# A change to a kernel

A Trainium2 kernel in raw Bass. Each change is traced through the code before it is run; then its result is given, and at the end why.

## The inputs

From the reference program:

~~~python
kernel_name = 'mk_adj_resnorm_d4_adj_r2_64a9f6'
~~~

The reference program's inputs, by name, type and shape:

~~~text
x: float32 [64, 128, 128]
adj: int32 [64, 128, 128]
nodemask: float32 [64, 128]
L0_gnn_W_fwd: float32 [128, 128]
L0_gnn_W_bwd: float32 [128, 128]
L0_gnn_W_loop: float32 [128, 128]
L0_gnn_Wg_fwd: float32 [128, 128]
L0_gnn_Wg_bwd: float32 [128, 128]
L0_gnn_Wg_loop: float32 [128, 128]
L0_gnn_b_fwd: float32 [39, 128]
L0_gnn_b_bwd: float32 [39, 128]
L0_gnn_b_loop: float32 [1, 128]
L0_gnn_bg_fwd: float32 [39, 128]
L0_gnn_bg_bwd: float32 [39, 128]
L0_gnn_bg_loop: float32 [1, 128]
L1_gnn_W: float32 [128, 128]
L1_gnn_a_1: float32 [128, 1]
L1_gnn_a_2: float32 [128, 1]
L1_gnn_a_12: float32 [128, 128]
L1_gnn_W_1: float32 [128, 128]
L1_gnn_W_2: float32 [128, 128]
L2_gnn_Wq: float32 [128, 128]
L2_gnn_bq: float32 [128]
L2_gnn_Wk: float32 [128, 128]
L2_gnn_bk: float32 [128]
L2_gnn_Wv: float32 [128, 128]
L2_gnn_bv: float32 [128]
L2_gnn_Wo: float32 [128, 128]
L2_gnn_bo: float32 [128]
L3_gnn_W: float32 [128, 128]
L3_gnn_a: float32 [32]
~~~

## The kernel

This version passes the check below. Parts that the changes do not touch are left out, as marked.

~~~python
from contextlib import ExitStack
import concourse.bass as bass
from concourse import mybir
F32 = mybir.dt.float32
BF16 = mybir.dt.bfloat16
I32 = mybir.dt.int32
ALU = mybir.AluOpType
ACT = mybir.ActivationFunctionType
AX = mybir.AxisListType
GRAPHS, N, D = 64, 128, 128
LAYERS = 4
G = 4
BATCHES = GRAPHS // G
W = G * D
HEADS = 8
HD = D // HEADS
HP = 32
HQ = 4
ALPHA = 0.2
EPS = 1e-5
MASKED = -1e30
LOWEST = -3e38
REL_LAST = 40
RELS = REL_LAST - 1
def need(eng, sem, value):
    if not isinstance(value, int) or value > 0:
        eng.wait_ge(sem, value)
def need_or(eng, sem, value, before, count):
    if isinstance(value, int) and value <= 0:
        eng.wait_ge(before, count)
    else:
        eng.wait_ge(sem, value)
AHEAD, BEHIND = 4, 14
LAP, EARLY = 6, 1
def graph(t):
    return 0 <= t < GRAPHS
def real(b):
    return not isinstance(b, int) or 0 <= b < BATCHES
def every_batch(eng, body, before=False, after=0):
    for b in range(-1 if before else 0, BATCHES + after):
        body(b, b % 2, b // 2)
def later_layers(layer1, layer2, layer3):
    for t in range(BATCHES + 1):
        layer1(t)
    for t in range(-4, 0):
        layer2(t)
    for t in range(3):
        layer1(BATCHES + 1 + t)
        layer2(t)
    two_layers(layer2, layer3)
def two_layers(layer2, layer3):
    for t in range(3, GRAPHS):
        layer2(t)
    for t in range(GRAPHS + BEHIND):
        layer2(GRAPHS + t)
        layer3(t)
def build(nc, t, out):
    ctx = ExitStack()
    with ctx:
        def sb(name, shape, dt=F32):
            return ctx.enter_context(nc.sbuf_tensor(name, shape, dt))
        sems = {}
        def sem(name):
            if name not in sems:
                sems[name] = ctx.enter_context(nc.semaphore(name))
            return sems[name]
        quad = ctx.enter_context(nc.psum_tensor("quad", [128, 2048], F32))
        pair = [quad[:, i * 1024:i * 1024 + 1024] for i in range(2)]
        pair += [ctx.enter_context(nc.psum_tensor(f"pair{i}", [128, 1024], F32))[:] for i in range(2, 4)]
        bank = [pair[i // 2][:, i % 2 * 512:i % 2 * 512 + 512] for i in range(8)]
        def cols(i, n=D):
            return slice(i * n, i * n + n)
        identf = sb("identf", [128, 128])
        identb = sb("identb", [128, 128], BF16)
        center = sb("center", [128, 128])
        headmask = sb("headmask", [128, HEADS])
        sel1 = sb("sel1", [128, HEADS * 128], BF16)
        sel2 = sb("sel2", [128, HEADS * 128], BF16)
        neghalf = sb("neghalf", [128, G])
        NAT = ["L0_gnn_W_loop", "L0_gnn_Wg_loop", "L1_gnn_W", "L1_gnn_a_12", "L2_gnn_Wq", "L2_gnn_Wk",
               "L2_gnn_Wv", "L2_gnn_Wo", "L3_gnn_W", "L0_gnn_W_fwd", "L0_gnn_Wg_fwd", "L0_gnn_W_bwd",
               "L0_gnn_Wg_bwd"]
        nat_all = sb("nat_all", [128, len(NAT) * 128])
        nat = {n: nat_all[:, cols(i)] for i, n in enumerate(NAT)}
        hg_w = {k: sb(f"hg_w_{k}", [128, 2 * D]) for k in ("loop", "fwd", "bwd")}
        hg_bias = sb("hg_bias", [128, 2 * D])
        bias_rest = sb("bias_rest", [128, 2 * D])
        bias_part = sb("bias_part", [128, 2 * D], BF16)
        bias3 = sb("bias3", [128, 4 * D], BF16)
        ones = sb("ones", [128, 128], BF16)
        minus_one = sb("minus_one", [128, 1])
        act_warm = sb("act_warm", [128, 1])
        a_cols = sb("a_cols", [128, 2])
        qk_bias = sb("qk_bias", [128, 4])
        evenodd = sb("evenodd", [128, 2])
        bk2 = sb("bk2", [128, 2])
        bvo = sb("bvo", [128, D])
        bo2 = sb("bo2", [128, D])
        bo_row = sb("bo_row", [128, D])
        a3_row = sb("a3_row", [128, 2 * HD])
        w12 = sb("w12", [128, 2 * D])
        w12c = sb("w12c", [128, 2 * D])
        w1T = sb("w1T", [128, 128])
        a12T = sb("a12T", [128, 128])
        a12w = sb("a12w", [128, 128])
        bil = sb("bil", [128, 128])
        wa1 = sb("wa1", [128, 128])
        gT = {k: sb(f"gT_{k}", [128, 128]) for k in ("loop", "fwd", "bwd")}
        qT_w = sb("qT_w", [128, 128])
        kT_w = sb("kT_w", [128, 128])
        vT_w = sb("vT_w", [128, 128])
        oT_w = sb("oT_w", [128, 128])
        a3_prod = sb("a3_prod", [128, 2 * D])
        a3_sum = sb("a3_sum", [128, 2 * HEADS])
        wh_w = sb("wh_w", [128, D + 2 * HEADS])
        X = sb("X", [128, GRAPHS * D])
        mask1 = sb("mask1", [128, GRAPHS * N], BF16)
        mask2 = sb("mask2", [128, GRAPHS * N], BF16)
        top = sb("top", [128, BATCHES])
        topmost = sb("topmost", [128, 1])
        toprow = sb("toprow", [1, 1])
        flag = sb("flag", [1, 1], I32)
        gx = sb("gx", [128, D])[:]
        xg = sb("xg", [128, D])
        xT = [sb(f"xT{s}", [128, W]) for s in range(2)]
        yb = [sb(f"yb{s}", [128, W]) for s in range(4)]
        bn = [sb(f"bn{s}", [128, G * 6]) for s in range(2)]
        mv = [sb(f"mv{s}", [128, G * 2]) for s in range(2)]
        rstd = [sb(f"rstd{s}", [128, G]) for s in range(2)]
        loopm = [sb(f"loopm{s}", [128, W]) for s in range(2)]
        hg = [sb(f"hg{s}", [128, 2 * W]) for s in range(2)]
        vals = [sb(f"vals{s}", [128, W]) for s in range(2)]
        work = [sb(f"work{s}", [128, 2 * W]) for s in range(2)]
        uT = [hg[s][:, 0:W] for s in range(2)]
        y2 = [hg[s][:, W:2 * W] for s in range(2)]
        small_t = vals
        lk = [work[s][:, 0:W] for s in range(2)]
        e1 = loopm
        pT1 = [work[s][:, W:2 * W] for s in range(2)]
        elu = [sb(f"elu{s}", [128, W]) for s in range(2)]
        xw1 = [sb(f"xw1{s}", [128, W]) for s in range(2)]
        z1 = [sb(f"z1{s}", [128, W]) for s in range(2)]
        nm1 = [sb(f"nm1{s}", [128, G]) for s in range(2)]
        den1 = [sb(f"den1{s}", [128, G]) for s in range(2)]
        rd1 = [sb(f"rd1{s}", [128, G]) for s in range(2)]
        y2x = [sb(f"y2x{s}", [128, G * (D + 1)]) for s in range(2)]
        qT = [uT[s] for s in range(2)]
        arena = sb("arena", [128, 16 * W])
        adj = arena[:].bitcast(I32)
        P2 = [arena[:, cols(i, 2 * W)] for i in range(3)]
        pT2 = [arena[:, cols(3 + i, 2 * W)] for i in range(2)]
        kk = [arena[:, cols(5 + i, 2 * W)] for i in range(2)]
        on = [arena[:, cols(14 + i, W)] for i in range(2)]
        onT = y2[0]
        RING3 = [work[0][:], work[1][:], P2[1], P2[2], P2[0]]
        t3 = kk
        vx = [sb(f"vx{s}", [128, G * HEADS * HP]) for s in range(2)]
        nmx2 = [sb(f"nmx2{i}", [128, HEADS]) for i in range(2)]
        rd3 = [sb(f"rd3{i}", [128, HEADS]) for i in range(2)]
        oT = [sb(f"oT{i}", [128, 2 * N]) for i in range(2)]
        eT = [sb(f"eT{s}", [128, W], BF16) for s in range(2)]
        ep = sb("ep", [128, G * 128], BF16)
        block = ctx.enter_context(nc.Block())
        def v3(ap, a):
            return ap.rearrange("p (a c) -> p a c", a=a)
        def x_of(b):
            return X[:, bass.ts(b, W)]
        def adj_of(b):
            return adj[:, bass.ts(b, W)]
        def heads_of(mask, b, g):
            return mask[:, bass.ts(G * b + g, N)].unsqueeze(1).broadcast_to([128, HQ, N])
        def terms_of(b):
            return mask1[:, bass.ts(b % 2, (G - 1) * HEADS * N)]
        def y_of(L, b):
            return yb[(b + 2) % 4 if L == 3 else b % 2]
        def z_of(g, n):
            return bank[6 + g // 2][:, g % 2 * (D + 1):g % 2 * (D + 1) + n]
        def first_k(b):
            return bank[1] if b < 0 else bank[7]
        def first_q(b):
            return bank[5] if b < 0 else bank[7]
        def rows_of(t):
            return RING3[t % 5]
        def pv_bank(g):
            return bank[6] if g < GRAPHS - 1 else bank[4]
        def proj(t):
            return bank[0] if t < 0 else bank[6]
        def out_bank(b):
            return bank[5] if b == BATCHES - 2 else bank[6]
        prep = []
        def add(dst, lhsT, rhs=None, after=-1):
            prep.append((dst, lhsT, rhs, after))
            return len(prep) - 1
# ... lines 194 to 216 left out
        def prep_bank(i):
            return bank[(1, 2, 6, 7)[i % 4]]
        def prep_copies(eng, copy, steps):
            for i in steps:
                dst = prep[i][0]
                eng.wait_ge(sem("prep_mm"), i + 1)
                copy(dst, prep_bank(i)[:, 0:dst.shape[-1]]).then_inc(sem("prep"), 1)
        def prep_pe(pe, steps):
            for i in steps:
                dst, lhsT, rhs, after = prep[i]
                need(pe, sem("prep"), max(after + 1, i - 3))
                o = prep_bank(i)[:, 0:dst.shape[-1]]
                if rhs is None:
                    last = nc.tensor.transpose(o, lhsT, identf[:])
                else:
                    last = nc.tensor.matmul(o, lhsT, rhs, start=True, stop=True)
                last.then_inc(sem("prep_mm"), 1)
            pe.wait_ge(sem("prep"), steps[-1] + 1)
# ... lines 235 to 240 left out
        rel = sb("rel", [128, 1])
        gmv, gbn, gln = mv[0][:, 0:2], bn[0][:, 0:6], vals[0][:, 2 * D:2 * D + 3]
        STEPS = GRAPHS * (RELS + 1)
        def read_flag(eng):
            eng.wait_ge(sem("flag_set"), 1)
            return eng.value_load(flag[0:1, 0:1], min_val=0, max_val=1)
        def if_general(eng, value, body):
            with eng.If(value > 0):
                eng.wait_ge(sem("L0_norm_done"), BATCHES)
                body(eng)
                eng.wait_ge(sem("G_again"), 16 * BATCHES)
        def general_steps(eng, step, bias=None):
            step(0, 0, True, 0)
            with eng.Fori(1, GRAPHS) as g:
                step(g, g, True, 0)
            with eng.Fori(0, RELS) as r:
                if bias:
                    bias(r)
                with eng.Fori(0, GRAPHS) as g:
                    step(GRAPHS * (r + 1) + g, g, False, r)
        def general_sync(sp, value):
            def body(sp):
                def bias(r):
                    sp.wait_ge(sem("G_hg"), GRAPHS * (r + 1))
                    for i, n in enumerate(("b_fwd", "bg_fwd", "b_bwd", "bg_bwd")):
                        src = t[f"L0_gnn_{n}"][bass.ds(r, 1), :].rearrange("a d -> (a d)").partition_broadcast(128)
                        sp.dma_start(gbias[:, cols(i)], src).then_inc(sem("G_bias"), 16)
                def load(i, g, loop, r):
                    need(sp, sem("G_sum"), i)
                    sp.dma_start(gx, t["x"][bass.ds(g, 1)].rearrange("g n d -> (g n) d")).then_inc(sem("G_x"), 16)
                    sp.dma_start(ga, t["adj"][bass.ds(g, 1)].rearrange("g n d -> (g n) d")).then_inc(sem("G_adj"), 16)
                general_steps(sp, load, bias)
                def again(g):
                    sp.wait_ge(sem("G_sum"), STEPS)
                    need(sp, sem("G_y"), g)
                    sp.dma_start(gx, t["x"][bass.ds(g, 1)].rearrange("g n d -> (g n) d")).then_inc(sem("G_x"), 16)
                    sp.wait_ge(sem("G_norm"), g + 1)
                    sp.dma_start(X[:, bass.ts(g, D)], xg[:]).then_inc(sem("G_kept"), 16)
# ... lines 279 to 285 left out
        def find_flag(dve):
            dve.wait_ge(sem("top_mm"), 1)
            nc.vector.tensor_reduce(toprow[:], bank[0][0:1, 0:128], AX.X, ALU.max).then_inc(sem("top_set"), 1)
            dve.wait_ge(sem("top_set"), 2)
            nc.vector.tensor_scalar(flag[:], toprow[:], 1.0, None, ALU.is_ge).then_inc(sem("flag_set"), 1)
        def general_dve(dve, value):
            def body(dve):
# ... lines 293 to 295 left out
                def bias(r):
                    dve.wait_ge(sem("G_onehot"), GRAPHS * (r + 1))
                    dve.wait_ge(sem("G_bias"), 64 * (r + 1))
                    nc.vector.tensor_scalar(rel[:], rel[:], 1.0, None, ALU.add).then_inc(sem("G_rel"), 1)
                def step(i, g, loop, r):
                    dve.wait_ge(sem("G_adj"), 16 * (i + 1))
# ... lines 302 to 304 left out
                    if not loop:
                        dve.wait_ge(sem("G_rel"), r + 3)
                        nc.vector.tensor_scalar(onehot[:, 0:N], bank[1][:, 0:N], rel[:], None, ALU.is_equal)
                    nc.vector.tensor_scalar(onehot[:, N:2 * N], gaf, rel[:], None, ALU.is_equal).then_inc(sem("G_onehot"), 1)
                    dve.wait_ge(sem("G_hg_mm"), i + 1)
                    if loop:
# ... lines 311 to 325 left out
                def norm(g):
# ... lines 327 to 331 left out
                    dve.wait_ge(sem("G_y"), g + 1)
                    nc.vector.bn_stats(gbn, yb[0][:, 0:D])
                    dve.drain()
                    nc.vector.bn_aggr(gmv, gbn)
                    dve.drain()
                    nc.vector.tensor_scalar(gln[:, 0:1], gmv[:, 0:1], -1.0, None, ALU.mult)
                    nc.vector.tensor_scalar(gln[:, 1:2], gmv[:, 1:2], EPS, None, ALU.add).then_inc(sem("G_stats"), 1)
                norm(0)
                with dve.Fori(1, GRAPHS) as g:
                    norm(g)
            if_general(dve, value, body)
        def masks_of_heads(dve):
            dve.wait_ge(sem("params"), sems["n_params"])
            dve.wait_ge(sem("pool_ready"), 1)
            nc.vector.tensor_reduce(evenodd[:], headmask[:].rearrange("p (a b) -> p b a", b=2), AX.X, ALU.add)\
              .then_inc(sem("kmask_set"), 1)
            dve.wait_ge(sem("kmask_set"), 1)
            nc.vector.tensor_scalar(bk2[:], evenodd[:], qk_bias[:, 1:2], None, ALU.mult).then_inc(sem("kmask_set"), 1)
        def late_weights(dve):
            dve.wait_ge(sem("prep"), bvo_at + 1)
            nc.vector.tensor_tensor(bo2[:], bvo[:], bo_row[:], ALU.add).then_inc(sem("bo_set"), 1)
            for half in range(2):
                nc.vector.tensor_tensor(v3(a3_prod[:, cols(half)], HEADS), v3(nat["L3_gnn_W"], HEADS),
                                        a3_row[:, cols(half, HD)].unsqueeze(1).broadcast_to([128, HEADS, HD]), ALU.mult)\
                  .then_inc(sem("dve_set"), 1)
            nc.vector.tensor_copy(wh_w[:, 0:D], nat["L3_gnn_W"])
            dve.wait_ge(sem("dve_set"), 5)
            nc.vector.tensor_reduce(a3_sum[:], v3(a3_prod[:], 2 * HEADS), AX.X, ALU.add).then_inc(sem("dve_set"), 1)
            dve.wait_ge(sem("dve_set"), 6)
            nc.vector.tensor_copy(wh_w[:, D:D + HEADS], a3_sum[:, HEADS:2 * HEADS])
            nc.vector.tensor_copy(wh_w[:, D + HEADS:], a3_sum[:, 0:HEADS])
        def general_act(act, value):
            def body(act):
                prep_copies(act, nc.scalar.copy, range(usual, len(prep)))
                def step(i, g, loop, r):
                    act.wait_ge(sem("G_hg"), i + 1)
                    gate = v3(ghg, 4)[:, 1:(2 if loop else 4):2, :]
                    nc.scalar.activation(gate, gate, ACT.Sigmoid).then_inc(sem("G_gate"), 1)
                general_steps(act, step)
            if_general(act, value, body)
        def general_pe(pe, value):
            def body(pe):
                prep_pe(pe, range(usual, len(prep)))
                def step(i, g, loop, r):
                    mm = nc.tensor.matmul
                    pe.wait_ge(sem("G_x"), 16 * (i + 1))
                    pe.wait_ge(sem("G_adjf"), i + 1)
                    nc.tensor.transpose(bank[0][:, 0:128], gx, identf[:])
                    nc.tensor.transpose(bank[1][:, 0:128], gaf, identf[:]).then_inc(sem("G_T_mm"), 1)
                    pe.wait_ge(sem("G_onehot"), i + 1)
                    if loop:
                        mm(bank[2][:, 0:2 * D], gxT, hg_w["loop"][:], start=True, stop=True).then_inc(sem("G_hg_mm"), 1)
                    else:
                        mm(bank[2][:, 0:2 * D], gxT, hg_w["fwd"][:], start=True, stop=True)
                        mm(bank[2][:, 2 * D:4 * D], gxT, hg_w["bwd"][:], start=True, stop=True).then_inc(sem("G_hg_mm"), 1)
                    pe.wait_ge(sem("G_vals"), i + 1)
                    if loop:
                        mm(bank[3][:, 0:D], onehot[:, N:2 * N], gvals[:, 0:D], start=True, stop=True).then_inc(sem("G_z_mm"), 1)
                    else:
                        mm(bank[3][:, 0:D], onehot[:, 0:N], gvals[:, 0:D], start=True, stop=False)
                        mm(bank[3][:, 0:D], onehot[:, N:2 * N], gvals[:, D:2 * D], start=False, stop=True).then_inc(sem("G_z_mm"), 1)
                general_steps(pe, step)
            if_general(pe, value, body)
        def general_pool(pool, value):
            def body(pool):
                def norm(g):
                    need(pool, sem("G_kept"), 16 * g)
                    pool.wait_ge(sem("G_stats"), g + 1)
                    nc.gpsimd.tensor_tensor(gln[:, 2:3], gln[:, 1:2], neghalf[:, 0:1], ALU.pow)
                    pool.drain()
                    nc.gpsimd.tensor_scalar(xg[:], yb[0][:, 0:D], gln[:, 0:1], gln[:, 2:3], ALU.add, ALU.mult)\
                      .then_inc(sem("G_norm"), 1)
                norm(0)
                with pool.Fori(1, GRAPHS) as g:
                    norm(g)
            if_general(pool, value, body)
        @block.sync
        def _(sp):
            for b in range(BATCHES):
                sp.dma_start(v3(x_of(b), G), t["x"][bass.ts(b, G)].rearrange("g n d -> n g d"))\
                  .then_inc(sem(f"x_loaded{b}"), 16)
                sp.dma_start(v3(adj_of(b), G), t["adj"][bass.ts(b, G)].rearrange("g n m -> n g m"))\
                  .then_inc(sem(f"adj_loaded{b}"), 16)
            general_sync(sp, read_flag(sp))
            sp.wait_ge(sem("pool_ready"), 1)
            sp.wait_ge(sem("L1_logits_mm"), BATCHES)
            for i in range(2 * (G - 1)):
                sp.dma_start(mask1[:, bass.ts(i, HEADS * N)], sel1[:]).then_inc(sem("L3_terms"), 16)
            sp.wait_ge(sem("L3_terms"), 32 * (G - 1))
            def terms(b):
                sp.wait_ge(sem("L3_eT"), b + 1)
                need(sp, sem("L3_s_mm"), G * (b - 1))
                for h in range(HEADS):
                    to = terms_of(b)[2 * HEADS + h:2 * HEADS + h + 65:32, :].rearrange("p (g c) -> p g c", g=G - 1)
                    sp.dma_start(to[:, :, cols(h)], eT[b % 2][h:h + 65:32, D:].rearrange("p (g c) -> p g c", g=G - 1))                      .then_inc(sem("L3_terms"), 16)
            for b in range(4):
                terms(b)
            for b in range(BATCHES):
                if real(b + 4):
                    terms(b + 4)
                sp.wait_ge(sem("L3_norm_done"), b + 1)
                sp.dma_start(out[bass.ts(b, G)].rearrange("g n d -> n g d"), v3(x_of(b), G)).then_inc(sem("stored"), 16)
            sp.wait_ge(sem("stored"), 16 * BATCHES)
        def norm_pow(pool, L, b, s, turn):
            pool.wait_ge(sem(f"L{L}_stats_done"), b + 1)
            nc.gpsimd.tensor_scalar(rstd[s][:], v3(mv[s][:], G)[:, :, 1], EPS, None, ALU.add)
            pool.drain()
            nc.gpsimd.tensor_tensor(rstd[s][:], rstd[s][:], neghalf[:], ALU.pow)
            pool.drain()
        def norm_scale(L, b, s, graphs):
            for g in graphs:
                last = nc.gpsimd.tensor_scalar(x_of(b)[:, cols(g)], y_of(L, b)[:, cols(g)], mv[s][:, 2 * g:2 * g + 1],
                                               rstd[s][:, g:g + 1], ALU.subtract, ALU.mult)
            if g == G - 1:
                last.then_inc(sem(f"L{L}_norm_done"), 1)
        def norm_pool(pool, L, b, s, turn):
            norm_pow(pool, L, b, s, turn)
            norm_scale(L, b, s, range(G))
        def y_slot_free(dve, L, b):
            if L == 3:
                if b in (2, 3):
                    dve.wait_ge(sem("L2_norm_done"), BATCHES - 3 + b)
                need(dve, sem("L3_norm_done"), b - 3)
            elif b < 2:
                if L > 0:
                    dve.wait_ge(sem(f"L{L - 1}_norm_done"), BATCHES - 1 + b)
            else:
                dve.wait_ge(sem(f"L{L}_norm_done"), b - 1)
        def stats_nodes(dve, L, b, s, graphs):
            dve.wait_ge(sem(f"L{L}_y_done"), b + 1)
            for g in graphs:
                nc.vector.bn_stats(bn[s][:, cols(g, 6)], y_of(L, b)[:, cols(g)])
        def stats_done(dve, L, s):
            dve.drain()
            for g in range(G):
                last = nc.vector.bn_aggr(mv[s][:, cols(g, 2)], bn[s][:, cols(g, 6)])
            last.then_inc(sem(f"L{L}_stats_done"), 1)
        def stats_dve(dve, L, b, s):
            stats_nodes(dve, L, b, s, range(G))
            stats_done(dve, L, s)
        @block.gpsimd
        def _(pool):
            nc.gpsimd.memset(bias_rest[:], 0.0)
            nc.gpsimd.memset(minus_one[:], -1.0)
            nc.gpsimd.memset(identf[:], 0.0).then_inc(sem("pool_set"), 1)
            steps = 1
            pool.wait_ge(sem("pool_set"), steps)
            def select(out_, pattern, base, op=ALU.not_equal, fill=1.0, step=1):
                nonlocal steps
                nc.gpsimd.affine_select(out=out_, in_=out_, compare_op=op, fill=fill, base=base,
                                        pattern=pattern, channel_multiplier=step).then_inc(sem("pool_set"), 1)
                steps += 1
                pool.wait_ge(sem("pool_set"), steps)
            select(identf[:], [[-1, 128]], 0)
            nc.gpsimd.memset(ones[:], 1.0)
            nc.gpsimd.tensor_copy(identb[:], identf[:]).then_inc(sem("ident"), 1)
            nc.gpsimd.memset(neghalf[:], -0.5)
            for s in range(2):
                nc.gpsimd.memset(v3(y2x[s][:], G)[:, :, D:D + 1], 1.0)
            nc.gpsimd.memset(center[:], 0.0)
            nc.gpsimd.memset(headmask[:], 1.0)
            nc.gpsimd.memset(sel1[:], 0.0)
            nc.gpsimd.memset(sel2[:], 0.0).then_inc(sem("pool_set"), 1)
            steps += 1
            pool.wait_ge(sem("pool_set"), steps)
            select(headmask[:], [[-HD, HEADS]], 0, ALU.is_ge, 0.0)
            select(headmask[:], [[HD, HEADS]], HD - 1, ALU.is_ge, 0.0, -1)
            for part in range(3):
                select(sel2[:].rearrange("p (h c) -> p h c", h=HEADS), [[-1, HEADS], [0, 128]], -32 * part)
                select(sel1[:].rearrange("p (h c) -> p h c", h=HEADS), [[-1, HEADS], [0, 128]], -32 * part - HEADS)
            select(center[:], [[0, 128]], 1 - D, fill=-1.0)
            select(center[:], [[-1, 128]], 0)
            select(center[:], [[1, 128]], 2 - 2 * D, fill=0.0)
            nc.gpsimd.memset(ep[:], 0.0).then_inc(sem("pool_set"), 1)
            pool.wait_ge(sem("pool_set"), steps + 1)
            nc.gpsimd.memset(ep[:].rearrange("p (g q c) -> p g q c", g=G, q=4)[:, :, 0:3, 2 * HEADS:3 * HEADS], 1.0)\
              .then_inc(sem("pool_ready"), 1)
            def layer0(b, s, turn):
                if b == BATCHES - 1:
                    value.append(read_flag(pool))
                norm_pool(pool, 0, b, s, turn)
            value = []
            every_batch(pool, layer0)
            general_pool(pool, value[0])
            def layer1(t):
                b = t - 4
                if real(b):
                    norm_pow(pool, 1, b, b % 2, b // 2)
                b = t - 1
                if real(b):
                    p = v3(lk[b % 2], G)
                    pool.wait_ge(sem("L1_max"), b + 1)
                    nc.gpsimd.tensor_tensor(p, p, nm1[b % 2][:].unsqueeze(2).broadcast_to([128, G, N]), ALU.add)\
                      .then_inc(sem("L1_less_max"), 1)
                b = t - 3
                if real(b):
                    pool.wait_ge(sem("L1_elu"), b + 1)
                    nc.gpsimd.tensor_tensor(yb[b % 2][:], elu[b % 2][:], x_of(b), ALU.add)\
                      .then_inc(sem("L1_y_done"), 1)
                b = t - 4
                if real(b):
                    norm_scale(1, b, b % 2, range(G))
            def layer2(t):
                if graph(t):
                    pool.wait_ge(sem("L2_max"), t + 1)
                    nc.gpsimd.tensor_tensor(v3(P2[t % 3], HEADS), v3(P2[t % 3], HEADS),
                                            nmx2[t % 2][:].unsqueeze(2).broadcast_to([128, HEADS, N]), ALU.add)\
                      .then_inc(sem("L2_less_max"), 1)
                b, j = t // G, t % G
                if j == 2 and real(b):
                    if b == 0:
                        pool.wait_ge(sem("bo_set"), 1)
                    pool.wait_ge(sem("L2_xT_mm"), b + 1)
                    x = v3(x_of(b), G)
                    nc.gpsimd.tensor_tensor(x, x, bo2[:].unsqueeze(1).broadcast_to([128, G, D]), ALU.add)\
                      .then_inc(sem("L2_x_bo"), 1)
                b, j = t // G - 3, t % G
                if j == 3 and real(b):
                    norm_pow(pool, 2, b, b % 2, b // 2)
                    norm_scale(2, b, b % 2, (0, 1))
                if j == 0 and real(b - 1):
                    norm_scale(2, b - 1, (b - 1) % 2, (2, 3))
            def layer3(t):
                if graph(t - 1):
                    pool.wait_ge(sem("L3_max"), t)
                    p = rows_of(t - 1)
                    nc.gpsimd.tensor_tensor(v3(p, HEADS), v3(p, HEADS),
                                            nmx2[(t - 1) % 2][:].unsqueeze(2).broadcast_to([128, HEADS, N]), ALU.subtract)\
                      .then_inc(sem("L3_less_max"), 1)
                b, j = t // G, t % G
                if j == 0 and real(b - 2):
                    pool.wait_ge(sem("L3_on"), G * (b - 1))
                    y = y_of(3, b - 2)
                    nc.gpsimd.tensor_tensor(y[:], y[:], x_of(b - 2), ALU.add).then_inc(sem("L3_y_done"), 1)
                if j == 3 and real(b - 2):
                    norm_pow(pool, 3, b - 2, b % 2, b // 2)
                    norm_scale(3, b - 2, b % 2, (0, 1))
                if j == 0 and real(b - 3):
                    norm_scale(3, b - 3, (b - 3) % 2, (2, 3))
            later_layers(layer1, layer2, layer3)
        @block.scalar
        def _(act):
            def row(ap, n):
                return ap.rearrange("a n -> (a n)").partition_broadcast(128) if len(ap.shape) == 2 else ap.partition_broadcast(128)
            def col(ap):
                return ap.rearrange("n a -> n a") if len(ap.shape) == 2 else ap.unsqueeze(1)
            act.dma_start(nat["L0_gnn_W_loop"], t["L0_gnn_W_loop"][:, :]).then_inc(sem("L0_params"), 16)
            act.dma_start(nat["L0_gnn_Wg_loop"], t["L0_gnn_Wg_loop"][:, :]).then_inc(sem("L0_params"), 16)
            act.wait_ge(sem("pool_set"), 1)
            for part in range(3):
                at = slice(32 * part, 32 * part + 1)
                for half, n in enumerate(("b_loop", "bg_loop")):
                    act.dma_start(bias_rest[at, cols(half)], t[f"L0_gnn_{n}"][:, :]).then_inc(sem("bias_loaded"), 16)
            nc.scalar.activation(act_warm[:], minus_one[:], ACT.Sigmoid)
            loads = [(nat[n], t[n][:, :]) for n in NAT[2:]]
            loads += [(a_cols[:, 0:1], col(t["L1_gnn_a_1"])), (a_cols[:, 1:2], col(t["L1_gnn_a_2"])),
                      (w12[:, 0:D], t["L1_gnn_W_1"][:, :]), (w12[:, D:2 * D], t["L1_gnn_W_2"][:, :]),
                      (qk_bias[:, 0:1], col(t["L2_gnn_bq"])), (qk_bias[:, 1:2], col(t["L2_gnn_bk"])),
                      (qk_bias[:, 3:4], col(t["L2_gnn_bv"])), (bo_row[:], row(t["L2_gnn_bo"], D)),
                      (a3_row[:], row(t["L3_gnn_a"], 2 * HD)),
                      (hg_bias[:, 0:D], row(t["L0_gnn_b_loop"], D)), (hg_bias[:, D:2 * D], row(t["L0_gnn_bg_loop"], D))]
            sems["n_params"] = 16 * len(loads)
            prep_copies(act, nc.scalar.copy, range(first))
# ... lines 595 to 663 left out
                    for i in range(2):
                        nc.scalar.copy(v3(y2x[s][:], G)[:, 2 * i:2 * i + 2, 0:D], v3(bank[3 + 2 * i], 2)[:, :, cols(1)])
                    for i in range(2):
                        last = nc.scalar.activation(v3(xw1[s][:, cols(i, 2 * D)], 2), v3(bank[3 + 2 * i], 2)[:, :, cols(0)],
                                                    ACT.Identity, bias=minus_one[:])
                    last.then_inc(sem("L1_xw"), 1)
            def slope(t):
                if graph(t):
                    act.wait_ge(sem("L3_s_mm"), t + 1)
                    need(act, sem("L3_max"), t - 1)
                    nc.scalar.activation(t3[t % 2], pair[t % 2], ACT.Relu, scale=ALPHA - 1.0).then_inc(sem("L3_scaled"), 1)
            def layer2(t):
                b, j = t // G, t % G
                if GRAPHS <= t < GRAPHS + EARLY:
                    slope(t - GRAPHS)
                if j == 1 and real(b + 1):
                    act.wait_ge(sem("L2_xT_mm"), b + 2)
                    need(act, sem("L2_v_mm"), b)
                    nc.scalar.copy(xT[(b + 1) % 2][:], proj(t - 1)).then_inc(sem("L2_xT"), 1)
                if t in (GRAPHS - 3, GRAPHS + 1):
                    first = t - GRAPHS + 3 >> 2
                    act.wait_ge(sem("L3_xT_mm"), first + 1)
                    nc.scalar.copy(xT[first][:], bank[6]).then_inc(sem("L3_xT"), 1)
                if t == GRAPHS - 1:
                    act.wait_ge(sem("L3_eT_mm"), 1)
                    nc.scalar.copy(eT[0][:], bank[7].bitcast(BF16)[:, 0:W]).then_inc(sem("L3_eT"), 1)
                if t == GRAPHS:
                    act.wait_ge(sem("L3_v_mm"), 1)
                    act.wait_ge(sem("L2_pv_mm"), GRAPHS - G)
                    nc.scalar.copy(vx[0][:].rearrange("p (a c) -> p a c", c=HP)[:, :, 0:HD],
                                   v3(bank[7], G * HEADS)).then_inc(sem("L3_v"), 1)
                if j == 1 and real(b):
                    act.wait_ge(sem("L2_v_mm"), b + 1)
                    need(act, sem("L2_pv_mm"), G * (b - 1))
                    nc.scalar.copy(vx[b % 2][:].rearrange("p (a c) -> p a c", c=HP)[:, :, 0:HD],
                                   v3(bank[7], G * HEADS)).then_inc(sem("L2_v"), 1)
                if j == 2 and real(b + 1):
                    act.wait_ge(sem("L2_k_mm"), b + 2)
                    need(act, sem("L2_s_mm"), G * b)
                    if b == -1:
                        act.wait_ge(sem("kmask_set"), 2)
                        act.wait_ge(sem("mask2_made"), BATCHES)
                    k = kk[(b + 1) % 2].rearrange("p (g e n) -> p e g n", g=G, e=2)
                    for e in range(2):
                        last = nc.scalar.activation(k[:, e], v3(first_k(b), G), ACT.Identity, bias=bk2[:, e:e + 1],
                                                    scale=evenodd[:, e:e + 1])
                    last.then_inc(sem("L2_k"), 1)
                if j == 3 and real(b + 1):
                    act.wait_ge(sem("L2_q_mm"), b + 2)
                    need(act, sem("L2_s_mm"), G * b)
                    nc.scalar.activation(qT[(b + 1) % 2], first_q(b), ACT.Identity, bias=qk_bias[:, 2:3],
                                         scale=HD ** -0.5).then_inc(sem("L2_q"), 1)
                if graph(t - 3):
                    act.wait_ge(sem("L2_pv_mm"), t - 2)
                    need(act, sem("L2_out_mm"), t - 4)
                    nc.scalar.copy(oT[(t - 3) % 2][:], pv_bank(t - 3)[:, 0:2 * N]).then_inc(sem("L2_oT"), 1)
                if graph(t - 1):
                    act.wait_ge(sem("L2_less_max"), t)
                    p = P2[(t - 1) % 3]
                    nc.scalar.activation(p, p, ACT.Exp).then_inc(sem("L2_exp"), 1)
                if graph(t - 2):
                    act.wait_ge(sem("L2_pT_mm"), t - 1)
                    need(act, sem("L2_pv_mm"), t - 3)
                    nc.scalar.copy(pT2[t % 2], pair[2]).then_inc(sem("L2_pT"), 1)
            def layer3(t):
                g = t - 5
                if graph(g):
                    act.wait_ge(sem("L3_pT_mm"), g + 1)
                    need(act, sem("L3_pv_mm"), g - 1)
                    nc.scalar.copy(pT2[g % 2], pair[2]).then_inc(sem("L3_pT"), 1)
                b, k = (t + AHEAD - 1) // G, (t + AHEAD - 1) % G
                if real(b) and b > 0:
                    if k == 0 and b > 1:
                        act.wait_ge(sem("L3_xT_mm"), b + 1)
                        need(act, sem("L3_v_mm"), b - 1)
                        nc.scalar.copy(xT[b % 2][:], bank[6]).then_inc(sem("L3_xT"), 1)
                if t >= EARLY:
                    slope(t)
                if graph(g):
                    act.wait_ge(sem("L3_pv_mm"), g + 1)
                    need(act, sem("L3_out_mm"), g - 1)
                    nc.scalar.copy(oT[g % 2][:], bank[7][:, 0:2 * N]).then_inc(sem("L3_oT"), 1)
                if k == 3 and real(b) and b > 0:
                    act.wait_ge(sem("L3_v_mm"), b + 1)
                    need(act, sem("L3_pv_mm"), G * (b - 1))
                    nc.scalar.copy(vx[b % 2][:].rearrange("p (a c) -> p a c", c=HP)[:, :, 0:HD],
                                   v3(bank[6], G * HEADS)).then_inc(sem("L3_v"), 1)
                if graph(t - 3):
                    act.wait_ge(sem("L3_less_max"), t - 2)
                    p = rows_of(t - 3)
                    nc.scalar.activation(p, p, ACT.Exp).then_inc(sem("L3_exp"), 1)
            later_layers(layer1, layer2, layer3)
        def split_e(dve, b, o):
            e = v3(o[:, 0:G * 2 * HEADS], G)
            dve.wait_ge(sem("L3_e_mm"), b + 1)
            need(dve, sem("L3_eT_mm"), b)
            for part in range(3):
                at = v3(ep[:], G)[:, :, 32 * part:32 * part + 2 * HEADS]
                need(dve, sem("L3_split"), 5 * b + 2 * part)
                nc.vector.tensor_copy(at, e).then_inc(sem("L3_split"), 1)
                if part < 2:
                    dve.wait_ge(sem("L3_split"), 5 * b + 2 * part + 1)
                    nc.vector.tensor_tensor(e, e, at, ALU.subtract).then_inc(sem("L3_split"), 1)
        @block.vector
        def _(dve):
            nc.vector.memset(bias3[:], 0.0).then_inc(sem("dve_set"), 1)
            dve.wait_ge(sem("dve_set"), 1)
            dve.wait_ge(sem("bias_loaded"), 96)
            for part in range(3):
                row = slice(32 * part, 32 * part + 1)
                nc.vector.tensor_copy(bias_part[:], bias_rest[:]).then_inc(sem("bias_split"), 1)
                dve.wait_ge(sem("bias_split"), 2 * part + 1)
                last = nc.vector.tensor_copy(v3(bias3[row, :], 2), bias_part[row, :].unsqueeze(1).broadcast_to([1, 2, 2 * D]))
                if part < 2:
                    last = nc.vector.tensor_tensor(bias_rest[:], bias_rest[:], bias_part[:], ALU.subtract)
                last.then_inc(sem("bias_split"), 1)
                if part < 2:
                    dve.wait_ge(sem("bias_split"), 2 * part + 2)
            for s in range(2):
                nc.vector.memset(vx[s][:], 0.0).then_inc(sem("dve_set"), 1)
            dve.wait_ge(sem("dve_set"), 3)
            for s in range(2):
                nc.vector.memset(vx[s][:].rearrange("p (a c) -> p a c", c=HP)[:, :, HD:HD + 1], 1.0)
            def layer0(b, s, turn):
                if real(b):
                    dve.wait_ge(sem(f"adj_loaded{b}"), 16)
                    need(dve, sem("L0_z_mm"), b - 1)
                    nc.vector.tensor_scalar(loopm[s][:], adj_of(b), 1.0, None, ALU.is_equal)
                    nc.vector.tensor_scalar(mask1[:, bass.ts(b, W)], adj_of(b), 0.0, MASKED, ALU.is_le, ALU.mult)
                    if b == BATCHES - 1:
                        dve.wait_ge(sem("L0_top"), BATCHES)
                        nc.vector.tensor_reduce(topmost[:], top[:], AX.X, ALU.max).then_inc(sem("top_set"), 1)
                    dve.wait_ge(sem("L0_gate"), b + 1)
                    for i in range(2):
                        last = nc.vector.tensor_tensor(v3(vals[s][:, cols(i, 2 * D)], 2), v3(bank[1 + 3 * s + i], 4)[:, 0:4:2, :],
                                                       v3(hg[s][:, cols(i, 2 * D)], 2), ALU.mult)
                    last.then_inc(sem("L0_vals"), 1)
                if real(b - 1):
                    dve.wait_ge(sem("L0_z_mm"), b)
                    y_slot_free(dve, 0, b - 1)
                    nc.vector.scalar_tensor_tensor(yb[1 - s][:], bank[3], 0.0, x_of(b - 1), ALU.max, ALU.add)\
                      .then_inc(sem("L0_y_done"), 1)
                    if b == BATCHES - 1:
                        find_flag(dve)
                    stats_dve(dve, 0, b - 1, 1 - s)
                if b == BATCHES - 1:
                    dve.wait_ge(sem("L0_hg_mm"), BATCHES)
                    for i in range(2):
                        nc.vector.memset(xT[i][96:128, :], 1.0).then_inc(sem("ones_row"), 1)
            every_batch(dve, layer0, after=1)
            general_dve(dve, read_flag(dve))
            masks_of_heads(dve)
            def layer1(t):
                if t == 1:
                    late_weights(dve)
                if real(t):
                    nc.vector.tensor_scalar(mask2[:, bass.ts(t, W)], adj_of(t), 0.0, MASKED, ALU.is_equal, ALU.mult)\
                      .then_inc(sem("mask2_made"), 1)
                b = t - 4
                if real(b):
                    stats_dve(dve, 1, b, b % 2)
                b = t - 1
                if real(b):
                    s = b % 2
                    dve.wait_ge(sem("L1_scaled"), b + 1)
                    need(dve, sem("L1_exp"), b - 1)
                    nc.vector.tensor_tensor(lk[s], bank[2], small_t[s][:], ALU.max).then_inc(sem("L1_leaky"), 1)
                    dve.wait_ge(sem("L1_leaky"), b + 1)
                    nc.vector.tensor_reduce(nm1[s][:], v3(lk[s], G), AX.X, ALU.max, negate=True).then_inc(sem("L1_max"), 1)
                b = t - 3
                if real(b):
                    s = b % 2
                    dve.wait_ge(sem("L1_elu_exp"), b + 1)
                    nc.vector.scalar_tensor_tensor(elu[s][:], z1[s][:], -1.0, elu[s][:], ALU.max, ALU.add)\
                      .then_inc(sem("L1_elu"), 1)
                b = t - 2
                if real(b):
                    s = b % 2
                    dve.wait_ge(sem("L1_z_mm"), b + 1)
                    nc.vector.reciprocal(rd1[s][:].rearrange("p (i g) -> p i g", i=2), v3(pair[3], 2)[:, :, D:2 * D + 2:D + 1])\
                      .then_inc(sem("L1_rden"), 1)
                    dve.wait_ge(sem("L1_rden"), b + 1)
                    for g in range(G):
                        last = nc.vector.scalar_tensor_tensor(z1[s][:, cols(g)], z_of(g, D), rd1[s][:, g:g + 1],
                                                              xw1[s][:, cols(g)], ALU.mult, ALU.add)
                    last.then_inc(sem("L1_z"), 1)
            def leaky_max(t):
                if graph(t):
                    p = rows_of(t)
                    if 2 <= t <= 4:
                        dve.wait_ge(sem("L2_pT_mm"), GRAPHS - 4 + t)
                    if t <= 1:
                        dve.wait_ge(sem("L2_less_max"), GRAPHS - 1 + t)
                    dve.wait_ge(sem("L3_scaled"), t + 1)
                    need(dve, sem("L3_pT_mm"), t - 4)
                    need(dve, sem("L3_less_max"), t - 1)
                    for h in range(HEADS):
                        last = nc.vector.tensor_tensor_reduce(p[:, cols(h)], pair[t % 2][:, cols(h)], t3[t % 2][:, cols(h)],
                                                              1.0, LOWEST, ALU.add, ALU.max, nmx2[t % 2][:, h:h + 1])
                    last.then_inc(sem("L3_max"), 1)
            def layer2(t):
                b, j = t // G, t % G
                if GRAPHS <= t < GRAPHS + EARLY:
                    leaky_max(t - GRAPHS)
                if t == GRAPHS + 2:
                    split_e(dve, 1, bank[6])
                if graph(t):
                    p = P2[t % 3].rearrange("p (s e n) -> p s e n", s=4, e=2)
                    s = quad[:].rearrange("p (s e n) -> p s e n", s=4, e=4)[:, :, 0:2]
                    dve.wait_ge(sem("L2_s_mm"), t + 1)
                    need(dve, sem("L2_pT_mm"), t - 2)
# ... lines 875 to 944 left out
            def transposes(dst, src, n):
                for i in range(n):
                    last = nc.tensor.transpose(dst[:, cols(i)], src[:, cols(i)], identf[:])
                return last
# ... lines 949 to 1039 left out
            def logit_terms(b, o):
                for i in range(G):
                    last = mm(o[:, cols(i, 2 * HEADS)], xT[b % 2][:, cols(i)], wh_w[:, D:], start=True, stop=True)
                last.then_inc(sem("L3_e_mm"), 1)
            def terms_back(b, o):
                pe.wait_ge(sem("L3_split"), 5 * (b + 1))
                for i in range(G):
                    last = nc.tensor.transpose(o.bitcast(BF16)[:, cols(i)], ep[:, cols(i)], identb[:])
                last.then_inc(sem("L3_eT_mm"), 1)
            def values(b, o):
                for i in range(G):
                    last = mm(o[:, cols(i)], xT[b % 2][:, cols(i)], wh_w[:, 0:D], start=True, stop=True)
                last.then_inc(sem("L3_v_mm"), 1)
            def back(b):
                if b < BATCHES - 2:
                    need(pe, sem("L2_oT"), G * (b + 2))
                elif b == BATCHES - 2:
                    pe.wait_ge(sem("L2_pT"), GRAPHS)
                else:
                    pe.wait_ge(sem("L3_v"), 2)
                pe.wait_ge(sem("L2_on"), G * (b + 1))
                transposes(out_bank(b), on[b % 2], G).then_inc(sem("L2_onT_mm"), 1)
            def project_out(b):
                pe.wait_ge(sem("L2_onT"), b + 1)
                for g in range(G):
                    last = mm(out_bank(b)[:, cols(g)], onT[:, cols(g)], oT_w[:], start=True, stop=True)
                last.then_inc(sem("L2_o_mm"), 1)
# ... lines 1067 to 1223 left out
def kernel(**inputs):
# ... lines 1225 to 1229 left out
    for name, value in inputs.items():
        a = np.ascontiguousarray(value)
        arrays[f"in_{name}"] = a
        handles[name] = nc.dram_tensor(f"in_{name}", a.shape, mybir.dt.from_np(a.dtype), kind="ExternalInput").ap()
    out = nc.dram_tensor("out", (GRAPHS, N, D), F32, kind="ExternalOutput").ap()
# ... lines 1235 to 1238 left out
~~~

## The check

Each version is built for the chip and then run in the instruction-level simulator with its race detector on. The run must end, and the outputs must be finite and agree with the reference within bounds. A version can fail by a data race, a semaphore race, a deadlock, NaN or inf, wrong values, a read of memory that it has not written, or a refusal by the build. The simulator fills memory that was never written with NaN and refuses most reads of bytes that still belong to an earlier tile.

## Change 1, to the kernel above

~~~diff
--- before.py
+++ after.py
@@ -77,6 +77,7 @@
         sel1 = sb("sel1", [128, HEADS * 128], BF16)
         sel2 = sb("sel2", [128, HEADS * 128], BF16)
         neghalf = sb("neghalf", [128, G])
+        eps4 = sb("eps4", [128, G])
         NAT = ["L0_gnn_W_loop", "L0_gnn_Wg_loop", "L1_gnn_W", "L1_gnn_a_12", "L2_gnn_Wq", "L2_gnn_Wk",
                "L2_gnn_Wv", "L2_gnn_Wo", "L3_gnn_W", "L0_gnn_W_fwd", "L0_gnn_Wg_fwd", "L0_gnn_W_bwd",
                "L0_gnn_Wg_bwd"]
@@ -434,8 +435,6 @@
             sp.wait_ge(sem("stored"), 16 * BATCHES)
         def norm_pow(pool, L, b, s, turn):
             pool.wait_ge(sem(f"L{L}_stats_done"), b + 1)
-            nc.gpsimd.tensor_scalar(rstd[s][:], v3(mv[s][:], G)[:, :, 1], EPS, None, ALU.add)
-            pool.drain()
             nc.gpsimd.tensor_tensor(rstd[s][:], rstd[s][:], neghalf[:], ALU.pow)
             pool.drain()
         def norm_scale(L, b, s, graphs):
@@ -464,8 +463,10 @@
         def stats_done(dve, L, s):
             dve.drain()
             for g in range(G):
-                last = nc.vector.bn_aggr(mv[s][:, cols(g, 2)], bn[s][:, cols(g, 6)])
-            last.then_inc(sem(f"L{L}_stats_done"), 1)
+                nc.vector.bn_aggr(mv[s][:, cols(g, 2)], bn[s][:, cols(g, 6)])
+            dve.drain()
+            m = v3(mv[s][:], G)
+            nc.vector.tensor_tensor(rstd[s][:], m[:, :, 1], eps4[:], ALU.add).then_inc(sem(f"L{L}_stats_done"), 1)
         def stats_dve(dve, L, b, s):
             stats_nodes(dve, L, b, s, range(G))
             stats_done(dve, L, s)
@@ -766,6 +767,7 @@
                     nc.vector.tensor_tensor(e, e, at, ALU.subtract).then_inc(sem("L3_split"), 1)
         @block.vector
         def _(dve):
+            nc.vector.memset(eps4[:], EPS)
             nc.vector.memset(bias3[:], 0.0).then_inc(sem("dve_set"), 1)
             dve.wait_ge(sem("dve_set"), 1)
             dve.wait_ge(sem("bias_loaded"), 96)
~~~

### Trace

1. The hunks, in order.
 - Hunk 1 adds the SBUF tensor `eps4`, [128, 4] F32, 16 bytes per partition.
 - Hunk 2 removes from `norm_pow` on Pool the add of EPS into `rstd[s]` and the drain after it. The `stats_done` wait and the in-place pow stay.
 - Hunk 3 has `stats_done` on DVE issue four `bn_aggr`, a second drain, then a `tensor_tensor` writing `rstd[s]` from column 1 of `mv[s]` and `eps4`. `L{L}_stats_done` now increments there.
 - Hunk 4 adds `nc.vector.memset(eps4[:], EPS)` as the first DVE instruction.

2. Space. The printed allocations add up to about: constants and weights 30,560 bytes, through `wh_w`; `X` and the two masks 65,536; flags, `gx` and `xg` 1,100; `xT` to `y2x` 53,664; `arena` 32,768; `vx` to `ep` 13,440; `rel` 4. That is 197,072 bytes before the change and 197,088 after it. Usable SBUF is about 208 KiB, or 212,992 bytes, so 16 more bytes fit. Any allocation in the left-out lines is not counted.

3. Is the new operand legal? `m = v3(mv[s][:], G)` is [128, 4, 2], and `m[:, :, 1]` is [128, 4] with step 2, offset 1, fp32. `eps4[:]` and `rstd[s][:]` are [128, 4]. All three are in SBUF from partition 0, so both inputs start in the same quadrant. The removed Pool line used the same view of `mv`, and column 1 of each pair is the variance. Nothing for the build to refuse.

4. Is `eps4` written before its first read? The memset is the first DVE instruction; the first read is in `stats_dve(dve, 0, 0, 0)`, issued at b = 1 of layer 0. The Trainium skill's Vector engine page warns that consecutive DVE instructions do not make a read-after-write safe. Between the two stand many instructions, semaphore waits and two explicit `dve.drain()`. The drains close it.

5. Does the add read finished `bn_aggr` results? The order is `bn_stats` x4, drain, `bn_aggr` x4, drain, add. The second drain empties the engine, so all four variances are written. The increment left `bn_aggr`, so does Pool still see the means? The add can only run after that drain, so its increment also covers `mv[s]`. Still one increment per batch: for b = 0, 1, 15 the waits want 1, 2, 16 and receive them.

6. Pool side. `pool.wait_ge(sem(f"L{L}_stats_done"), b + 1)` stands before the pow, so the DVE write of `rstd[s]` is ordered ahead of its read. The removed drain separated only the removed add from the pow; the drain after the pow still stands before `norm_scale`. Nothing else was ordered by the lost one.

7. New hazard: DVE now overwrites `rstd[s]`, formerly touched by Pool alone. Can DVE at batch b run over Pool's use for b-2?
 - Layer 0, b = 2, s = 0: DVE's write of y waits in `y_slot_free` on `L0_norm_done` >= 1, which the last `norm_scale` instruction of batch 0 raises, and stats follow that. For b = 15 it waits for 14, which covers batch 13. Batches 0 and 1 have no earlier user.
 - Layer 1, b = 2: stats wait for `L1_y_done` >= 3. Pool issues y for 2 at t = 5, after `norm_scale(1, 0, ...)` at t = 4; each Pool core takes its share of each instruction in order, and completion joins all eight cores. Every core has therefore finished its part of batch 0's normalization.

8. Between layers: L1 b = 0 stats need `L1_y_done` >= 1, issued by Pool after all sixteen `norm_pool(0, ...)`. Both slots are then free.

9. Layers 2 and 3 split `norm_scale` into graphs (0, 1) and later (2, 3). Could an early DVE write damage graphs 2 and 3? In layer 3, y for b is issued at j = 0 of t = 4(b + 2), while `norm_scale(3, b-2, ..., (2, 3))` was issued at t = 4(b + 1), one batch earlier. Stats for b follow that y. The layer 2 call sites on DVE are left out. There every `norm_scale` instruction reads both `mv[s]` and `rstd[s]`; the four `bn_aggr` rewrite all of `mv[s]` before the new add, so any order that guards those writes reaches the later add too. The pow precedes `norm_scale` on Pool with a drain between, so its write is covered too.

10. Other users: the general path takes `mv[0]` and `bn[0]` as `gmv` and `gbn`, but not `rstd`. No printed line elsewhere reads `rstd`. The arithmetic is unchanged: fp32 variance plus 1e-5, then pow -0.5. No new wait is added, so no new cycle.

11. Weighing: the riskiest access is DVE's write of `rstd[s]` against Pool's `norm_scale` two batches earlier. `dve.wait_ge(sem(f"L{L}_y_done"), b + 1)`, with the norm-done or Pool order behind it, closes it on the printed lines. No fault remains; the forecast is that the version passes, with residual doubt in layer 2's unseen calls.

Verdict before the run: it passes the check (chance of passing: 92 in 100).

### Result

The version passed the check.

## Why change 1 passed

A near version failed with a data race:

~~~text
RaceCondition: Single-core race (core 0)
READ(eps4) without proper synchronization with prior op WRITE(eps4) which is Pool instruction #13, but this READ is only synchronized with Pool instructions through #11.
Prior Instruction I-410 :  PL Memset out=[dt.float32@eps4_set:[[4, 128], [1, 4]]] mode=Const constant=925353388 
Current Instruction I-3583 : DVE TensorTensor out=[dt.float32@rstd0_set:[[4, 128], [1, 4]]] in=[dt.float32@mv0_set+1:[[8, 128], [2, 4]], dt.float32@eps4_set:[[4, 128], [1, 4]]] op=AluOpType.add  update:S[L0_stats_done]++1
~~~

From that version to this one:

~~~diff
--- before.py
+++ after.py
@@ -488,5 +488,4 @@
             nc.gpsimd.tensor_copy(identb[:], identf[:]).then_inc(sem("ident"), 1)
             nc.gpsimd.memset(neghalf[:], -0.5)
-            nc.gpsimd.memset(eps4[:], EPS)
             for s in range(2):
                 nc.gpsimd.memset(v3(y2x[s][:], G)[:, :, D:D + 1], 1.0)
@@ -769,4 +768,5 @@
         @block.vector
         def _(dve):
+            nc.vector.memset(eps4[:], EPS)
             nc.vector.memset(bias3[:], 0.0).then_inc(sem("dve_set"), 1)
             dve.wait_ge(sem("dve_set"), 1)
~~~

The easiest place to break was the first read of `eps4`. DVE reads it in the new `tensor_tensor` of `stats_done`, so its writer must be ordered before that read. Here the writer is `nc.vector.memset(eps4[:], EPS)`, the first DVE instruction. The two `dve.drain()` calls in `stats_done` stand between it and the add, and the second also separates `bn_aggr` from the add.

The near version put the memset on Pool. The message names that pair: I-410, Pool instruction #13, writes `eps4`, and I-3583 on DVE reads it while synchronized with Pool only through #11. The memset there carried no increment. DVE's printed `dve.wait_ge(sem("pool_ready"), 1)` stands in `masks_of_heads`, issued after layer 0's batches, so too late for the first read. Moving the memset to DVE removes the cross-engine edge.

The deciding rule comes from the message: a read must be synchronized with the other engine's write. The Vector engine page of the Trainium skill adds that consecutive DVE instructions alone do not make a read-after-write safe, which is why the drains matter.

`rstd[s]`, now written by DVE, is ordered against Pool's earlier reads by the `L{L}_y_done` and norm-done waits on the printed lines; layer 2's calls on DVE are left out.

The trace in hindsight. The forecast was right. Step 4 decided it: it found the writer on the reader's own engine with drains between, the point on which the near version failed. Step 2 recounts to 197,072 and 197,088 bytes against about 208 KiB. Step 7's waits (1 for batch 2, 14 for batch 15) and step 9's t = 4(b + 2) against 4(b + 1) also hold. Step 9 rested partly on left-out layer 2 lines, bridged by the `mv[s]` argument: whatever guards the `bn_aggr` writes also guards the later add. The pass settles that doubt for the checker's run, as well as the space left open by unseen allocations; a chip run of this version is not run.

To carry over. When a change adds a constant tile read by one engine, check which engine writes it and which wait or drain orders that write before the first read; a wait for the writer's engine that the reader reaches only after that read does not help.
